# A change to a kernel

A Trainium2 kernel in raw Bass. Each change is traced through the code before it is run; then its result is given, and at the end why.

## The inputs

The reference program's inputs, by name, type and shape:

~~~text
x: float32 [6250, 128]
src: int32 [100000]
dst: int32 [100000]
L0_gnn_W: float32 [128, 128]
L0_gnn_att_src: float32 [8, 16]
L0_gnn_att_dst: float32 [8, 16]
L0_gnn_bias: float32 [128]
L0_gnn_bn_gamma: float32 [128]
L0_gnn_bn_beta: float32 [128]
L1_gnn_W: float32 [128, 128]
L1_gnn_b: float32 [128]
L1_gnn_gamma: float32 [128]
L1_gnn_beta: float32 [128]
L2_gnn_W_pre: float32 [256, 128]
L2_gnn_b_pre: float32 [128]
L2_gnn_W_post: float32 [1664, 128]
L2_gnn_b_post: float32 [128]
L2_gnn_W_lin: float32 [128, 128]
L2_gnn_b_lin: float32 [128]
L2_gnn_gamma: float32 [128]
L2_gnn_beta: float32 [128]
L3_gnn_W_l: float32 [128, 128]
L3_gnn_b_l: float32 [128]
L3_gnn_W_r: float32 [128, 128]
L3_gnn_b_r: float32 [128]
L3_gnn_att: float32 [128]
L3_gnn_bias: float32 [128]
~~~

## The kernel

This version passes the check below. Parts that the changes do not touch are left out, as marked.

~~~python
import concourse.bass as bass
from concourse import mybir
from contextlib import ExitStack
import math
F32, I32, BF16 = mybir.dt.float32, mybir.dt.int32, mybir.dt.bfloat16
ALU, ACT, AX = mybir.AluOpType, mybir.ActivationFunctionType, mybir.AxisListType
P = 128
D = 128
N = 6250
E = 100000
TILES = -(-N // P)
LAST = N - (TILES - 1) * P
# ... lines 13 to 17 left out
STEPS = GROUPS * GROUP
IT = -(-(STEPS + GROUP) // P)
SPAD = IT * P
SLOTS = GROUP * P
BIG = 1e38
HEADS, HF = 8, 16
LN_EPS = BN_EPS = STD_EPS = 1e-5
SOFTMAX_EPS = 1e-16
SLOPE = 0.2
AVG_LOG = math.log(17.0)
SRC_ROWS = 125
SRC_COLS = E // SRC_ROWS
PICKS = -(-CHUNKS // GROUP)
PICKED = PICKS * GROUP
RING = 16
COUNTED = GROUP
COUNTS = SRC_COLS // COUNTED
CH = 4
NCH = -(-TILES // CH)
PNA_PARTS = 13
# ... lines 38 to 43 stand in the diff
        g[name] = ctx.enter_context(nc.sbuf_tensor(name, shape, dt))
    g["gathered"] = [ctx.enter_context(nc.semaphore(f"gathered{b}")) for b in range(4)]
    g["rows_gathered"] = [16 * IT, 0, 0, 0]
    g["picked"] = [ctx.enter_context(nc.semaphore(f"picked{r}")) for r in range(4)]
    sb("eye", [P, P], F32)
    sb("iota_row", [P, P], F32)
    sb("iota_col", [P, 1], F32)
    sb("ones", [P, P], F32)
    sb("mhalf", [P, P], F32)
    sb("loc", [P, SPAD], F32)
    sb("src_idx", [P, SPAD], I32)
    sb("chunk_src", [P, PICKED], I32)
    sb("rows", [65, SPAD], I32)
    g["tile_row"], g["slot_row"] = g["rows"][0:1, :], g["rows"][32:33, :]
    g["batch_row"] = g["rows"][64:65, 0:GROUPS]
    sb("rs_out", [P, TILES], F32)
    sb("cnt", [P, TILES], F32)
    sb("X", [P, TILES, D], F32)
    sb("end_idx", [P, TILES], I32)
    sb("norms", [P, 6], F32)
# ... lines 64 to 67 left out
    sb("W2", [D, 2 * D], F32)
# ... lines 69 to 71 left out
    sb("W3", [D, 2 * D + 1], F32)
    sb("b3", [P, 2 * D + 1], F32)
# ... lines 74 to 92 left out
def wait(eng, sem, value):
    if isinstance(value, int) and value <= 0:
        return
    eng.wait_ge(sem, value)
# ... lines 97 to 141 left out
def build_steps(nc, g, x, src, dst, w, H0, XPA, lo_f, hi_f):
    with ExitStack() as ctx:
        def sb(name, shape, dt):
            return ctx.enter_context(nc.sbuf_tensor(name, shape, dt))
        sem = Semaphores(nc, g, "")
        CN = 3
# ... lines 148 to 161 left out
        before = sb("before", [P, IT, SPAD], BF16)
# ... lines 163 to 192 left out
        HT = sb("HT", [P, 2, CN * P], F32)
# ... lines 194 to 209 left out
        weight_loads = [
# ... lines 211 to 213 left out
            (g["W2"][:, 0:D], w["L2_gnn_W_pre"][D:2 * D, :]), (g["W2"][:, D:2 * D], w["L2_gnn_W_pre"][0:D, :]),
            (g["b_pre"][:], w["L2_gnn_b_pre"].partition_broadcast(P)),
            (g["W3"][:, 0:D], w["L3_gnn_W_l"]), (g["W3"][:, D + 1:2 * D + 1], w["L3_gnn_W_r"]),
            (g["b3"][:, 0:D], w["L3_gnn_b_l"].partition_broadcast(P)),
            (g["b3"][:, D + 1:2 * D + 1], w["L3_gnn_b_r"].partition_broadcast(P)),
# ... lines 219 to 264 left out
        def piece(c):
            return slice(c * XCN * CN, (c + 1) * XCN * CN)
        def own_tiles(j):
            return slice(j * CN, min((j + 1) * CN, TILES))
        def own_width(j):
            return min((j + 1) * CN, TILES) - j * CN
        def root_tiles(i):
            return slice(i * RT, min((i + 1) * RT, TILES))
        with nc.Block() as block:
            @block.gpsimd
            def _(pool):
# ... lines 276 to 290 left out
                def root(i):
                    rows = rstd[:, root_tiles(i)]
                    pool.wait_ge(n_var, i + 1)
                    pool.tensor_scalar(rows, row_mv[:, root_tiles(i), 1], 1.0, LN_EPS, ALU.mult, ALU.add).then_inc(n_scaled, 1)
                    pool.wait_ge(n_scaled, i + 1)
                    pool.tensor_tensor(rows, rows, g["mhalf"][:, 0:rows.shape[1]], ALU.pow).then_inc(n_root, 1)
# ... lines 297 to 363 left out
            def _(act):
# ... lines 365 to 373 left out
                def columns_of(j):
                    act.wait_ge(n_turned, j + 1)
                    wait(act, n_product, j - 1)
                    cols = slice(0, own_width(j) * P)
                    nc.scalar.copy(HT[:, j % 2, cols], ps_t[:, j % 2, cols]).then_inc(n_ht, 1)
                def products_of(j):
                    act.wait_ge(n_product, j + 1)
                    nc.scalar.copy(XPA[:, own_tiles(j), :], (ps_p, ps_o)[j % 2][:, 0:own_width(j) * NC0].rearrange("p (u n) -> p u n", n=NC0)).then_inc(n_xpa, 1)
                act.wait_ge(w_turned, 1)
                nc.scalar.copy(WT[:], ps_t[:, 0, 0:P]).then_inc(wt_in, 1)
                act.wait_ge(w_product, 1)
                nc.scalar.copy(g["W0"][:, D:NC0], ps_t[:, 2, 0:2 * HEADS]).then_inc(w_done, 1)
                for j in range(NCN + 2):
# ... lines 387 to 390 left out
                    if j >= 2:
                        products_of(j - 2)
# ... lines 393 to 395 left out
            def _(dve):
# ... lines 397 to 461 left out
                then(V.tensor_tensor(tile_c[:], iota_p[:], chunk_f[:], ALU.subtract))
                then(V.tensor_scalar(tile_c[:], tile_c[:], float(TILES - 1), float(P), ALU.min, ALU.mult))
                for h in range(2):
                    cols = slice(h * HALF, (h + 1) * HALF)
                    ins = V.tensor_tensor(tile_f[:, cols], iota_s[0:1, cols], ps_c[0:1, h, 0:HALF], ALU.subtract)
# ... lines 467 to 487 left out
                V.tensor_tensor(locp[:], ef[:, :, P:2 * P], V_tile, ALU.subtract).then_inc(turned, 1)
# ... lines 489 to 503 left out
                def cols(k):
                    return slice(k * P, (k + 1) * P)
                for k in range(IT):
                    dve.wait_ge(edges_turned, k + 1)
                    wide = slice(k * P, min((k + 1) * P, PICKED))
# ... lines 509 to 533 left out
            def _(pe):
# ... lines 535 to 551 left out
                def project(j):
                    pe.wait_ge(n_ht, j + 1)
                    wait(pe, n_xpa, j - 1)
                    for u in range(own_width(j)):
                        ins = nc.tensor.matmul((ps_p, ps_o)[j % 2][:, u * NC0:(u + 1) * NC0], HT[:, j % 2, u * P:(u + 1) * P],
# ... lines 557 to 591 left out
def per_feature(v, tiles=TILES):
    return v.unsqueeze(1).to_broadcast([P, tiles, v.shape[1]])
class ResidualNorm:
    def __init__(self, nc, g, ctx, name, norm, ch, products, rows_ring, residual=True):
        self.nc, self.g, self.ch, self.residual = nc, g, ch, residual
        self.n = -(-TILES // ch)
        self.R = rows_ring
        def sb(n, shape, dt=F32):
            return ctx.enter_context(nc.sbuf_tensor(name + n, shape, dt))
# ... lines 601 to 612 left out
        self.H = sb("H", [P, rows_ring, ch, D])
        self.TB = ctx.enter_context(nc.psum_tensor(name + "TB", [P, 2, 512], F32))
        self.TP = None
        if products:
            self.HT = sb("HT", [P, 2, ch, P])
# ... lines 618 to 621 left out
        self.col_mean = sem("col_mean")
        self.col_var = sem("col_var")
        self.col_root = sem("col_root")
        self.col_step = sem("col_step")
        self.col_ready = sem("col_ready")
        self.applied = sem("applied")
        self.tb_done = sem("tb_done")
        self.x_in = sem("x_in")
        self.row_stats = sem("row_stats")
        self.row_var = sem("row_var")
        self.scaled = sem("scaled")
        self.root = sem("root")
        self.nmr_done = sem("nmr_done")
        self.h_done = sem("h_done")
        self.xh_done = sem("xh_done")
        self.turned = sem("turned")
        self.ht_in = sem("ht_in")
        self.product = sem("product")
        self.taken = sem("taken")
    def tiles(self, j):
# ... lines 642 to 647 stand in the diff
        act.wait_ge(self.ut_turned, j + 1)
        self.nc.scalar.activation(self.UT[:, self.cols(j)], self.TB[:, j % 2, 0:self.width(j) * P], ACT.Identity,
                                  bias=bias).then_inc(self.ut_in, 1)
    def column_stats(self, dve, j):
        lo = j * self.ch * P
        dve.wait_ge(self.ut_in, j + 1)
        self.nc.vector.bn_stats(self.cs[:, j, :], self.UT[:, lo:min(N, lo + self.ch * P)]).then_inc(self.col_stats, 1)
    def column_scale(self, dve):
        V = self.nc.vector
        dve.wait_ge(self.col_stats, self.n)
        V.bn_aggr(self.cmv[:], self.cs[:].rearrange("p k s -> p (k s)")).then_inc(self.col_mean, 1)
        dve.wait_ge(self.col_root, 1)
        V.tensor_tensor(self.scl[:], self.ccol[:], self.gamma, ALU.mult).then_inc(self.col_step, 1)
        dve.wait_ge(self.col_step, 1)
        V.scalar_tensor_tensor(self.shf[:], self.cmv[:, 0:1], -1.0, self.scl[:], ALU.mult, ALU.mult).then_inc(self.col_step, 1)
        dve.wait_ge(self.col_step, 2)
        V.tensor_tensor(self.shf[:], self.shf[:], self.beta, ALU.add).then_inc(self.col_ready, 1)
    def column_root(self, pool):
        pool.wait_ge(self.col_mean, 1)
        pool.tensor_scalar(self.ccol[:], self.cmv[:, 1:2], 1.0, BN_EPS, ALU.mult, ALU.add).then_inc(self.col_var, 1)
# ... lines 668 to 673 left out
    def back(self, pe, j, rows=None):
        pe.wait_ge(self.applied, j + 1)
        wait(pe, self.x_in, j - 1)
        for u in range(self.width(j)):
            t = j * self.ch + u
            out, column = self.TB[:, j % 2, u * P:(u + 1) * P], self.UT[:, t * P:(t + 1) * P]
            if rows is None:
                ins = self.nc.tensor.transpose(out, column, self.g["eye"][:])
            else:
                self.nc.tensor.matmul(out, column, self.g["eye"][:], start=True, stop=False)
                ins = self.nc.tensor.matmul(out, self.g["eye"][:], rows[:, t, :], start=False, stop=True)
# ... lines 685 to 689 left out
    def statistics(self, dve, j):
        V = self.nc.vector
        t0 = j * self.ch
# ... lines 693 to 710 left out
    def normalise(self, act, j):
        act.wait_ge(self.nmr_done, j + 1)
        if self.residual:
            wait(act, self.xh_done, j - self.R + 1)
        wait(act, self.turned if self.TP is not None else self.taken, j - self.R + 1)
        for u in range(self.width(j)):
            t = j * self.ch + u
            ins = self.nc.scalar.activation(self.H[:, j % self.R, u, :], self.g["X"][:, t, :], ACT.Relu,
                                            bias=self.nmr[:, t:t + 1], scale=self.rstd[:, t:t + 1])
        ins.then_inc(self.h_done, 1)
    def add_rows(self, pool, j):
        X = self.g["X"][:, self.tiles(j), :]
        pool.wait_ge(self.h_done, j + 1)
        pool.tensor_tensor(X, X, self.H[:, j % self.R, 0:self.width(j), :], ALU.add).then_inc(self.xh_done, 1)
    def turn(self, pe, j):
        pe.wait_ge(self.h_done, j + 1)
        wait(pe, self.ht_in, j - 1)
        for u in range(self.width(j)):
            ins = self.nc.tensor.transpose(self.TP[:, j % 2, u * P:(u + 1) * P], self.H[:, j % self.R, u, :], self.g["eye"][:])
        ins.then_inc(self.turned, 1)
# ... lines 731 to 737 stand in the diff
    def __init__(self, eng, sem, before):
        self.eng, self.sem, self.n = eng, sem, before
    def then(self, ins):
        ins.then_inc(self.sem, 1)
        self.n = self.n + 1
        self.eng.wait_ge(self.sem, self.n)
def gather_step(g, pool, table, out, step, gathered):
    pool.indirect_dma_start(out=out, out_offset=None, in_=table,
                            in_offset=bass.IndirectOffsetOnAxis(ap=g["src_idx"][:, step:step + 1], axis=0)).then_inc(gathered, 16)
def onehot_rows(nodes, loc, k):
    return (nodes[:].unsqueeze(1).to_broadcast([P, GROUP, P]),
            loc[:, bass.ds(k * GROUP, GROUP)].unsqueeze(2).to_broadcast([P, GROUP, P]))
def gat_pass(nc, g, table, XPA, ACC, lo_f, hi_f):
    heads, hd, AC = HEADS, HF, ACC.shape[2]
    own_slope, destination = XPA[:, :, D:D + heads], XPA[:, :, D + heads:D + 2 * heads]
    WC = D + heads
    ROWS = GROUP * heads
    CHANGES = GROUP + 2
    with ExitStack() as ctx:
        def sb(n, shape, dt=F32):
            return ctx.enter_context(nc.sbuf_tensor("e_" + n, shape, dt))
        def ps(n, shape):
            return ctx.enter_context(nc.psum_tensor("e_" + n, shape, F32))
# ... lines 761 to 765 left out
        S = sb("S", [P, 2, GROUP, P])
# ... lines 767 to 802 left out
        before, beyond = ET[0:ROWS, 192:193], ET[0:ROWS, 200:201]
# ... lines 804 to 856 left out
        with nc.Block() as block:
# ... lines 858 to 901 left out
            def _(act):
# ... lines 903 to 910 left out
                def squares(k, b, steps):
                    if steps[0] == 0:
                        nc.scalar.copy(LOC[:, b, :], g["loc"][:, bass.ds(k * GROUP, GROUP)]).then_inc(loc_in, 1)
# ... lines 914 to 921 left out
                def weights(k, b):
# ... lines 923 to 925 left out
                    nc.scalar.copy(weight, RH[:, b % 2, :, D:WC]).then_inc(p_done, 1)
                def whole_steps(k, b):
                    wait_alone(act, beyond_done, k - 1, stood)
                    nc.scalar.copy(passed[:, b % 2].rearrange("o d (h s) -> o d h s", h=heads),
# ... lines 930 to 953 left out
            def _(dve):
# ... lines 955 to 961 left out
                c.then(V.tensor_tensor(exact, destination, split[:, :, 0, :], ALU.subtract))
                c.then(V.tensor_copy(split[:, :, 1, :], exact))
                c.then(V.tensor_tensor(exact, exact, split[:, :, 1, :], ALU.subtract))
# ... lines 965 to 970 left out
                for h in range(2):
                    cols = slice(h * STEPS // 2, (h + 1) * STEPS // 2)
# ... lines 973 to 1009 left out
                def maxima(k, b):
# ... lines 1011 to 1017 left out
                    V.scalar_tensor_tensor(drop[:], MF[:, p, 0:1], before, CM[:, 0:1],
                                           ALU.add, ALU.subtract).then_inc(drop_done, 1)
                def differences(k, b):
                    p = b % 2
                    dve.wait_ge(stab_done, k + 1)
                    V.tensor_tensor(DIF[:], SC[:, p], stab, ALU.subtract).then_inc(dif_done, 1)
                    V.tensor_tensor(RH[:, p, :, WC:AC], stab.rearrange("p h s -> p s h"),
                                    has[:, bass.ds(k * GROUP, GROUP)].unsqueeze(2).to_broadcast([P, GROUP, heads]), ALU.mult)
                def weighted_rows(k, b, parts):
                    if parts[0] == 0:
                        dve.wait_ge(p_done, k + 1)
                    for part in parts:
                        steps = slice(part * GROUP // 4, (part + 1) * GROUP // 4)
# ... lines 1031 to 1039 left out
                def rescale(k, tiles):
                    dve.wait_ge(r_done, k + 1)
                    dve.wait_ge(acc_done, CHANGES * k + 1)
                    for cols in (slice(0, D), slice(D, WC)):
                        rows = ACC[:, bass.ds(tiles[0], 1), cols].rearrange("p o (h f) -> p (o h) f", h=heads)
                        V.tensor_tensor(rows, rows, R[:].unsqueeze(2).to_broadcast([P, heads, rows.shape[2]]),
# ... lines 1046 to 1172 left out
def gatv2_pass(nc, g, table, minus_xr, ACC, att):
    AC = D + 1
    HALF = GROUP // 2
    with ExitStack() as ctx:
        def sb(n, shape, dt=F32):
            return ctx.enter_context(nc.sbuf_tensor("v_" + n, shape, dt))
        sem = Semaphores(nc, g, "v_")
        G = sb("G", [P, 4, GROUP, AC + 1])
        XR = sb("XR", [P, TILES, 3, D], BF16)
# ... lines 1182 to 1189 left out
        S = sb("S", [P, 2, GROUP, P])
# ... lines 1191 to 1213 left out
        last_row, before = ROWS[0:1, 160:160 + GROUP], ROWS[0:GROUP, 192:193]
# ... lines 1215 to 1255 left out
        def half(h):
            return slice(h * HALF * P, (h + 1) * HALF * P)
        with nc.Block() as block:
# ... lines 1259 to 1302 left out
            def _(act):
                for j in range(PARTS + 1):
                    if j < PARTS:
                        tiles = slice(j * per, (j + 1) * per)
                        nc.scalar.copy(XR[:, tiles, 0, :], minus_xr[:, tiles, :]).then_inc(high_split, 1)
                    if j >= 1:
                        tiles = slice((j - 1) * per, j * per)
                        act.wait_ge(acc_done, j)
                        nc.scalar.copy(XR[:, tiles, 1, :], minus_xr[:, tiles, :]).then_inc(middle_split, 1)
# ... lines 1312 to 1320 left out
                def destinations(k, h):
                    wait_alone(act, nx_done, 2 * k + h + 1, stood)
                    wait_alone(act, lz_done, 2 * (k - 1) + h + 1, stood)
                    nc.scalar.copy(NXS[:, half(h)], NX[:]).then_inc(nxs_done, 1)
# ... lines 1325 to 1329 left out
                def weighted_rows(k, b):
                    wait_alone(act, r_done, k, stood)
                    wait_alone(act, weights_done, k + 1, stood)
                    nc.scalar.copy(PW[:], NX[:, 0:2 * GROUP]).then_inc(pw_done, 1)
# ... lines 1334 to 1353 left out
            def _(dve):
# ... lines 1355 to 1359 left out
                for j in range(PARTS + 1):
                    if j < PARTS:
                        tiles = slice(j * per, (j + 1) * per)
                        dve.wait_ge(high_split, j + 1)
                        V.tensor_tensor(minus_xr[:, tiles, :], minus_xr[:, tiles, :], XR[:, tiles, 0, :], ALU.subtract).then_inc(acc_done, 1)
                    if j >= 1:
                        tiles = slice((j - 1) * per, j * per)
                        dve.wait_ge(middle_split, j)
                        ins = V.tensor_tensor(XR[:, tiles, 2, :], minus_xr[:, tiles, :], XR[:, tiles, 1, :], ALU.subtract)
# ... lines 1369 to 1376 left out
                def larger(k, h):
# ... lines 1378 to 1380 left out
                    V.tensor_tensor(LZ[:, half(h)], GT[:, half(h)], NXS[:, half(h)], ALU.max).then_inc(lz_done, 1)
# ... lines 1382 to 1403 left out
                def maxima(k, b):
# ... lines 1405 to 1409 left out
                    V.scalar_tensor_tensor(drop[:], MF[:, c, 0:1], before, CM[:, 0:1], ALU.add, ALU.subtract).then_inc(drop_done, 1)
                    V.tensor_tensor(DIF[:], scores, CM[:], ALU.subtract).then_inc(dif_done, 1)
# ... lines 1412 to 1459 left out
            def _(pe):
                def tiles_of(k):
                    return load_tiles(nc, mybir.EngineType.PE, g["tile_row"], k * GROUP, GROUP)
                def destinations(k, b, tiles, h):
# ... lines 1464 to 1467 left out
                    for s in range(HALF):
                        step = h * HALF + s
                        for part in range(3):
                            ins = nc.tensor.matmul(NX[:, s * P:(s + 1) * P],
                                                   XR[:, bass.ds(tiles[step], 1), part, :].rearrange("p o d -> p (o d)"),
# ... lines 1473 to 1552 left out
def sum_pass(nc, g, table, ACC, w):
# ... lines 1554 to 1557 left out
    with ExitStack() as ctx:
        sem = Semaphores(nc, g, name)
        G = ctx.enter_context(nc.sbuf_tensor(name + "G", [P, RING * GROUP, AC], F32))
        S = ctx.enter_context(nc.sbuf_tensor(name + "S", [P, 2, GROUP, P], F32))
# ... lines 1562 to 1584 left out
        with nc.Block() as block:
# ... lines 1586 to 1594 left out
            def _(act):
# ... lines 1596 to 1598 left out
                for q in range(BATCHES):
# ... lines 1600 to 1602 left out
                    nc.scalar.copy(WT[:, 0:turned, :], FUSED[:, 0:turned * P].rearrange("p (u n) -> p u n", n=P)).then_inc(wt_in, 1)
                    act.wait_ge(w_product, q + 1)
                    if q == BATCHES - 1:
                        nc.scalar.activation(g["W3"][:, D:D + 1], FUSED[:, 4 * P - 3:4 * P - 2], ACT.Copy, scale=SLOPE)
                        nc.scalar.activation(g["b3"][:, D:D + 1], FUSED[:, 4 * P - 2:4 * P - 1], ACT.Copy, scale=SLOPE)
                        nc.scalar.activation(g["b_fused"][:], FUSED[:, 4 * P - 1:4 * P], ACT.Identity, bias=b_lin[:])
                    nc.scalar.copy(g["WF"][:, batch(q).start:batch(q).stop, :], FUSED[:, 0:width * D].rearrange("p (u d) -> p u d", d=D)).then_inc(w_done, 1)
# ... lines 1610 to 1640 left out
            def _(pe):
                pe.wait_ge(weights_in, 16 * 4)
                for q in range(BATCHES):
# ... lines 1644 to 1646 left out
                    if q == BATCHES - 1:
                        ins = nc.tensor.transpose(FUSED[:, len(batch(q)) * P:(len(batch(q)) + 1) * P], g["W3"][:, 0:D], g["eye"][:])
# ... lines 1649 to 1670 left out
class PnaFinish:
    def __init__(self, nc, g, ctx, XR):
        self.nc, self.g = nc, g
        flat = XR[:].rearrange("p t d -> p (t d)")
# ... lines 1675 to 1683 left out
    def ends_of_tile(self, pool, j, u, t, rows=(STEPS + 1) * P):
        pool.indirect_dma_start(out=self.LH[:, j % PNA_RING, u].rearrange("p m d -> p (m d)"), out_offset=None, in_=self.g["ends2"][0:rows, :],
                                in_offset=bass.IndirectOffsetOnAxis(ap=self.g["end_idx"][:, t:t + 1], axis=0)).then_inc(self.lh_in[j % PNA_RING], 16)
    def own_rows(self, sp, j):
        tiles = slice(j * PNA_CP, min((j + 1) * PNA_CP, TILES))
# ... lines 1689 to 1693 left out
        V = self.nc.vector
# ... lines 1695 to 1700 left out
def moments_pass(nc, g, table, extremes, ACC, fin):
    name = "m_"
    Q = 4
    PAIRS = GROUP // 2
    with ExitStack() as ctx:
        def sb(n, shape, dt=F32):
            return ctx.enter_context(nc.sbuf_tensor(name + n, shape, dt))
# ... lines 1708 to 1710 left out
        S = sb("S", [P, 2, GROUP, P])
# ... lines 1712 to 1743 left out
        stored = [[sem(f"stored{c}{q}") for q in range(PAIRS)] for c in range(2)]
# ... lines 1745 to 1758 left out
        with nc.Block() as block:
            @block.gpsimd
            def _(pool):
# ... lines 1762 to 1780 left out
                for c in range(2):
                    for q in range(PAIRS):
                        pool.wait_ge(stored[c][q], 16 * (GROUPS // 2 - 2))
# ... lines 1784 to 1786 left out
            def _(sp):
                clear_retired(g, sp)
                rows = extremes.rearrange("(s p) c -> p s c", p=P)
                def masks(k, b):
                    sp.dma_start(MS[:, b, :], g["row_start"][bass.ds(k * SLOTS, SLOTS)].partition_broadcast(P)).then_inc(masks_in[b], 16)
                def body(k, i, b):
# ... lines 1793 to 1795 left out
                    for q in range(PAIRS):
                        sp.wait_ge(xb_done, PAIRS * k + q + 1)
                        sp.dma_start(rows[:, bass.ds(k * GROUP + 2 * q + 1, 2), :], XB[:, b % 2, q]).then_inc(stored[b % 2][q], 16)
# ... lines 1799 to 1801 left out
                sp.dma_start(rows[:, 0, :], zero[:]).then_inc(zero_stored, 16)
# ... lines 1803 to 1806 left out
                for c in range(2):
                    for q in range(PAIRS):
                        sp.wait_ge(stored[c][q], 16 * (GROUPS // 2))
            @block.scalar
            def _(act):
# ... lines 1812 to 1819 left out
                def back(k, i, b):
                    for q in range(PAIRS):
                        wait_alone(act, bk_done, PAIRS * k + q + 1, stood)
                        if not (isinstance(k, int) and k < 2):
                            wait_alone(act, stored[b % 2][q], 16 * (2 * i + b // 2), stood)
                        nc.scalar.copy(XB[:, b % 2, q], BK[:, q % 2, :].rearrange("p (s c) -> p s c", s=2)).then_inc(xb_done, 1)
                def onehots(k, b):
                    nc.scalar.copy(LOC[:, b % 2, :], g["loc"][:, bass.ds(k * GROUP, GROUP)]).then_inc(loc_in, 1)
# ... lines 1828 to 1850 left out
            def _(dve):
# ... lines 1852 to 1865 left out
                def rows_of_ends():
# ... lines 1867 to 1881 left out
                    c.then(V.tensor_tensor(upto_tile[:], upto_tile[:], sums_f[:, 1, :], ALU.subtract))
# ... lines 1883 to 1908 left out
            def _(pe):
# ... lines 1910 to 1951 left out
                for m, rows in enumerate((not_later, all_ones)):
                    ins = nc.tensor.matmul(UPTO[:, m].rearrange("p c t -> p (c t)"), rows[:], digits[:].rearrange("p c t -> p (c t)"),
# ... lines 1954 to 1961 left out
def gat_to_gcn(nc, g, ACC, XPA, H0):
    with ExitStack() as ctx:
        def sb(n, shape):
            return ctx.enter_context(nc.sbuf_tensor("f0_" + n, shape, F32))
        st = ResidualNorm(nc, g, ctx, "r0_", 0, CH, False, 4)
        sem = st.sem
        T = sb("T", [P, TILES, D])
# ... lines 1969 to 1977 left out
        stored = sem("stored")
        with nc.Block() as block:
# ... lines 1980 to 1989 left out
            def _(sp):
                clear_retired(g, sp)
                rows = g["tab1"].rearrange("(t p) d -> p t d", p=P)
                for j in range(st.n):
                    sp.wait_ge(st.taken, j + 1)
                    sp.dma_start(rows[:, st.tiles(j), :], T[:, st.tiles(j), :]).then_inc(stored, 16)
                sp.wait_ge(stored, 16 * st.n)
# ... lines 1997 to 2009 left out
            def _(pe):
                for j in range(st.n):
                    wait(pe, st.ut_in, j - 1)
                    pe.wait_ge(own_scaled, j + 1)
                    for u in range(st.width(j)):
                        t = j * CH + u
# ... lines 2016 to 2022 left out
            def _(dve):
# ... lines 2024 to 2031 left out
                c.then(V.tensor_tensor(r[:], r[:], mx[:], ALU.subtract))
                c.then(V.tensor_tensor(es, es, mx[:], ALU.subtract))
# ... lines 2034 to 2039 left out
                def by_head(rows, weight, j, done):
                    heads = rows[:, st.tiles(j), 0:D].rearrange("p t (h f) -> p t h f", h=HEADS)
# ... lines 2042 to 2051 left out
                for j in range(st.n + 3):
                    if j < st.n:
                        st.add(dve, j)
                        st.statistics(dve, j)
                    if 0 <= j - 1 < st.n:
                        st.shift(dve, j - 1)
                    i = j - 3
                    if i >= 0:
                        dve.wait_ge(st.h_done, i + 1)
                        V.tensor_tensor(T[:, st.tiles(i), :], st.H[:, i % st.R, 0:st.width(i), :],
                                        g["rs_out"][:, st.tiles(i)].unsqueeze(2).to_broadcast([P, st.width(i), D]),
                                        ALU.mult).then_inc(st.taken, 1)
        sem.retire()
def gcn_to_pna(nc, g, ACC):
    with ExitStack() as ctx:
        def sb(n, shape, dt=F32):
            return ctx.enter_context(nc.sbuf_tensor("f1_" + n, shape, dt))
        st = ResidualNorm(nc, g, ctx, "r1_", 1, CH, True, 4)
        sem = st.sem
        AT = sb("AT", [P, 2, CH * P])
        HTF = sb("HTF", [P, TILES, P])
        B = sb("B", [P, TILES, D])
# ... lines 2074 to 2079 stand in the diff
        a_turned = sem("a_turned")
        at_in = sem("at_in")
        b_in = sem("b_in")
        stored = sem("stored")
        with nc.Block() as block:
            @block.gpsimd
            def _(pool):
                pool.wait_ge(counted, 2)
                for j in range(st.n):
                    rs = rs_in[:, st.tiles(j)]
                    pool.tensor_tensor(rs, rs, g["mhalf"][:, 0:st.width(j)], ALU.pow).then_inc(rs_root, 1)
                st.column_root(pool)
                for j in range(st.n + 2):
                    if j < st.n:
                        st.row_root(pool, j)
                    if j >= 2:
                        st.add_rows(pool, j - 2)
            @block.sync
            def _(sp):
                clear_retired(g, sp)
                tab2, own = (g[n].rearrange("(t p) d -> p t d", p=P) for n in ("tab2", "own2"))
                for j in range(st.n):
                    tl = st.tiles(j)
                    sp.wait_ge(st.ht_in, j + 1)
                    sp.dma_start(g["ht2"][:, st.cols(j)], HTF[:, tl, :].rearrange("p t n -> p (t n)")).then_inc(stored, 16)
                    sp.wait_ge(b_in, j + 1)
                    sp.dma_start(tab2[:, tl, :], B[:, tl, :]).then_inc(stored, 16)
                    sp.wait_ge(st.taken, j + 1)
                    sp.dma_start(own[:, tl, :], PD[:, tl, :]).then_inc(stored, 16)
                sp.wait_ge(stored, 16 * 3 * st.n)
            @block.scalar
            def _(act):
                for j in range(st.n + 1):
                    if j < st.n:
                        act.wait_ge(a_turned, j + 1)
                        wait(act, st.ut_turned, j - 1)
                        nc.scalar.copy(AT[:, j % 2, 0:st.width(j) * P], st.TP[:, j % 2, 0:st.width(j) * P]).then_inc(at_in, 1)
                    if j >= 1:
                        st.columns_in(act, j - 1, g["b1"][:])
                for j in range(st.n + 4):
                    if j < st.n:
                        st.apply(act, j)
                    if 0 <= j - 2 < st.n:
                        st.normalise(act, j - 2)
                    if 0 <= j - 3 < st.n:
                        st.turned_in(act, j - 3, HTF[:, st.tiles(j - 3), :])
# ... lines 2126 to 2132 stand in the diff
                    if j < st.n:
                        pe.wait_ge(rows_scaled, j + 1)
                        wait(pe, at_in, j - 1)
                        for u in range(st.width(j)):
                            ins = nc.tensor.transpose(st.TP[:, j % 2, u * P:(u + 1) * P], ACC[:, j * CH + u, 0:D], g["eye"][:])
                        ins.then_inc(a_turned, 1)
                    i = j - 1
                    if i >= 0:
                        pe.wait_ge(at_in, i + 1)
                        wait(pe, st.ut_in, i - 1)
                        nc.tensor.matmul(st.TB[:, i % 2, 0:st.width(i) * P], g["W1"][:], AT[:, i % 2, 0:st.width(i) * P],
                                         start=True, stop=True).then_inc(st.ut_turned, 1)
                for j in range(st.n + 3):
                    if j < st.n:
                        st.back(pe, j)
                    if 0 <= j - 2 < st.n:
                        st.turn(pe, j - 2)
                    i = j - 3
                    if i >= 0:
# ... lines 2152 to 2161 stand in the diff
                V = nc.vector
                V.tensor_copy(g["cnt"][:], ACC[:, :, D]).then_inc(counted, 1)
                V.tensor_scalar(rs_in[:], ACC[:, :, D], 1.0, None, ALU.max).then_inc(counted, 1)
                for j in range(st.n + 3):
                    if j < st.n:
                        rows = ACC[:, st.tiles(j), 0:D]
                        dve.wait_ge(rs_root, j + 1)
                        V.tensor_tensor(rows, rows, rs_in[:, st.tiles(j)].unsqueeze(2).to_broadcast([P, st.width(j), D]),
                                        ALU.mult).then_inc(rows_scaled, 1)
                    if j >= 3:
                        st.column_stats(dve, j - 3)
                st.column_scale(dve)
                for j in range(st.n + 4):
                    if j < st.n:
                        st.add(dve, j)
                        st.statistics(dve, j)
                    if 0 <= j - 1 < st.n:
# ... lines 2179 to 2186 stand in the diff
    CP = PNA_CP
    RING = PNA_RING
    PARTS = 13
    URING = 3
    with ExitStack() as ctx:
        def sb(n, shape, dt=F32):
            return ctx.enter_context(nc.sbuf_tensor("f2_" + n, shape, dt))
        st = ResidualNorm(nc, g, ctx, "r2_", 2, CP, True, 3, residual=False)
        sem = st.sem
        mean, sq, T = ACC[:, :, 0:D], ACC[:, :, D:2 * D], ACC[:, :, 0:D + 1]
        OWN, LH = fin.OWN, fin.LH
        HR = sb("HR", [P, RING, CP * P])
        M2 = sb("M2", [P, 2, CP, D])
        HP = sb("HP", [P, 2, 4, P])
        T0 = sb("T0", [P, 2, D])
        U = sb("U", [P, URING, D])
        s1, s2, has, rd = fin.s1, fin.s2, fin.has, fin.rd
        OP = ctx.enter_context(nc.psum_tensor("f2_OP", [P, 4, 512], F32))
        own_in, lh_in = fin.own_in, fin.lh_in
        hr_in = [sem(f"hr_in{b}") for b in range(RING)]
        meaned = sem("meaned")
        scaled = sem("scaled2")
        owned = sem("owned")
        squared = sem("squared")
        varied = sem("varied")
        clipped = sem("clipped")
        rooted = sem("rooted")
        lh_added = sem("lh_added")
        added = sem("added")
        p_turned = sem("p_turned")
        hp_in = sem("hp_in")
        p_product = sem("p_product")
        t0_in = sem("t0_in")
        second = sem("second")
        u_done = sem("u_done")
# ... lines 2222 to 2227 stand in the diff
                for j in range(PNA_AHEAD, st.n):
                    wait(pool, p_turned, upto[j - RING] if j >= RING else 0)
                    for u in range(st.width(j)):
                        fin.ends_of_tile(pool, j, u, j * CP + u)
                st.column_root(pool)
                for j in range(st.n):
                    st.row_root(pool, j)
            @block.sync
            def _(sp):
                clear_retired(g, sp)
                for j in range(st.n):
                    w = st.width(j)
                    if j >= RING:
                        sp.wait_ge(added, j - RING + 1)
                        sp.wait_ge(lh_added, j - RING + 1)
                        sp.wait_ge(p_product, upto[j - RING])
                        fin.own_rows(sp, j)
# ... lines 2245 to 2252 stand in the diff
                def square(j):
                    act.wait_ge(meaned, j + 1)
                    wait(act, varied, j - 1)
                    nc.scalar.activation(M2[:, j % 2, 0:st.width(j), :], mean[:, st.tiles(j), :], ACT.Square).then_inc(squared, 1)
                def root(j):
                    act.wait_ge(clipped, j + 1)
                    nc.scalar.activation(sq[:, st.tiles(j), :], sq[:, st.tiles(j), :], ACT.Sqrt).then_inc(rooted, 1)
                def parts_in(t):
                    act.wait_ge(p_turned, t + 1)
                    wait(act, p_product, t - 1)
                    nc.scalar.copy(HP[:, t % 2], st.TP[:, t % 2, :].rearrange("p (a n) -> p a n", a=4)).then_inc(hp_in, 1)
                def first_term(t):
                    act.wait_ge(p_product, t + 1)
                    wait(act, u_done, t - 1)
                    nc.scalar.copy(T0[:, t % 2], OP[:, t % 2, 0:D]).then_inc(t0_in, 1)
                def columns_in(j):
                    act.wait_ge(u_turned, upto[j])
                    nc.scalar.activation(st.UT[:, st.cols(j)], st.TB[:, j % 2, 0:st.width(j) * P], ACT.Identity,
                                         bias=g["b_fused"][:]).then_inc(st.ut_in, 1)
                for j in range(2):
                    square(j)
                    root(j)
                for t in range(TILES):
                    j = t // CP
# ... lines 2277 to 2279 left out
                    if t % CP == 0 and j + 2 < st.n:
                        square(j + 2)
                    if t % CP == 1 and j >= 2:
                        columns_in(j - 2)
                    if t % CP == 2 and j + 2 < st.n:
                        root(j + 2)
                first_term(TILES - 1)
                for j in range((TILES - 2) // CP - 1, st.n):
# ... lines 2288 to 2296 left out
            def _(pe):
                def turn(t):
                    j, u = t // CP, t % CP
# ... lines 2300 to 2307 left out
                def multiply(t):
                    j, u = t // CP, t % CP
# ... lines 2310 to 2313 left out
                    for a in range(4):
                        nc.tensor.matmul(OP[:, t % 2, 0:3 * D].rearrange("p (r d) -> p r d", r=3), HP[:, t % 2, a, :],
                                         g["WF"][:, 1 + a:PARTS:4, :], start=(a == 0), stop=False)
                    nc.tensor.matmul(OP[:, t % 2, 0:D], HR[:, j % RING, u * P:(u + 1) * P], g["WF"][:, 0, :],
                                     start=False, stop=True).then_inc(p_product, 1)
                def turn_out(t):
                    j, u = t // CP, t % CP
                    pe.wait_ge(u_done, t + 1)
                    if u == 0:
                        wait(pe, st.ut_in, j - 1)
                    nc.tensor.transpose(st.TB[:, j % 2, u * P:(u + 1) * P], U[:, t % URING], g["eye"][:]).then_inc(u_turned, 1)
                for t in range(TILES + 3):
                    if t < TILES:
                        turn(t)
                    if 0 <= t - 1 < TILES:
                        multiply(t - 1)
                    if t >= 3:
                        turn_out(t - 3)
                for j in range(st.n + 3):
                    if j < st.n:
                        st.back(pe, j)
                    if 0 <= j - 2 < st.n:
                        st.turn(pe, j - 2)
# ... lines 2337 to 2349 stand in the diff
                def by_tile(v, j):
                    return v[:, st.tiles(j)].unsqueeze(2).to_broadcast([P, st.width(j), D])
                def moments(j):
                    tl, w = st.tiles(j), st.width(j)
                    V.tensor_tensor(mean[:, tl, :], mean[:, tl, :], by_tile(rd, j), ALU.mult).then_inc(meaned, 1)
                    V.tensor_tensor(sq[:, tl, :], sq[:, tl, :], by_tile(rd, j), ALU.mult).then_inc(scaled, 1)
                    own = OWN[:, j % RING, 0:w, :]
                    dve.wait_ge(own_in[j % RING], 16 * (j // RING + 1))
                    V.tensor_tensor(own, own, by_tile(has, j), ALU.mult).then_inc(owned, 1)
                def deviations(j):
                    tl, w = st.tiles(j), st.width(j)
                    dve.wait_ge(squared, j + 1)
                    dve.wait_ge(scaled, j + 1)
                    V.tensor_tensor(sq[:, tl, :], sq[:, tl, :], M2[:, j % 2, 0:w, :], ALU.subtract).then_inc(varied, 1)
                    dve.wait_ge(owned, j + 1)
                    V.tensor_tensor(mean[:, tl, :], mean[:, tl, :], OWN[:, j % RING, 0:w, :], ALU.add).then_inc(added, 1)
                    dve.wait_ge(varied, j + 1)
                    V.tensor_scalar(sq[:, tl, :], sq[:, tl, :], 0.0, STD_EPS, ALU.max, ALU.add).then_inc(clipped, 1)
                def ends_of_runs(j):
                    w = st.width(j)
# ... lines 2370 to 2373 left out
                def other_terms(t):
                    dve.wait_ge(t0_in, t + 1)
                    V.scalar_tensor_tensor(T0[:, t % 2], OP[:, t % 2, D:2 * D], s1[:, t:t + 1], T0[:, t % 2], ALU.mult, ALU.add).then_inc(second, 1)
                    wait(dve, u_turned, t - URING + 1)
                    dve.wait_ge(second, t + 1)
                    V.scalar_tensor_tensor(U[:, t % URING], OP[:, t % 2, 2 * D:3 * D], s2[:, t:t + 1], T0[:, t % 2],
# ... lines 2380 to 2383 left out
                    ends_of_runs(j)
                for t in range(TILES):
                    j = t // CP
                    if t % CP == 0 and j + 2 < st.n:
                        moments(j + 2)
                    if t >= 1:
                        other_terms(t - 1)
                    if t % CP == 1 and j + 2 < st.n:
                        deviations(j + 2)
                        ends_of_runs(j + 2)
                    if t % CP == 2 and j >= 2:
                        st.column_stats(dve, j - 2)
                other_terms(TILES - 1)
                for j in range((TILES - 3) // CP - 1, st.n):
                    st.column_stats(dve, j)
                st.column_scale(dve)
                for j in range(st.n + 4):
                    if j < st.n:
                        st.add(dve, j)
                        st.statistics(dve, j)
# ... lines 2404 to 2416 stand in the diff
        g["loc_end"] = ctx.enter_context(nc.sbuf_tensor("loc_end", [P, SPAD], F32))
        H0 = ctx.enter_context(nc.sbuf_tensor("H0", [P, TILES, D], F32))
        XPA = ctx.enter_context(nc.sbuf_tensor("XPA", [P, TILES, D + 2 * HEADS], F32))
        lo_f = ctx.enter_context(nc.sbuf_tensor("lo_f", [SRC_ROWS, SRC_COLS], BF16))
        hi_f = ctx.enter_context(nc.sbuf_tensor("hi_f", [SRC_ROWS, SRC_COLS], BF16))
        build_steps(nc, g, w["x"], w["src"], w["dst"], w, H0, XPA, lo_f, hi_f)
        ACC = ctx.enter_context(nc.sbuf_tensor("ACC0", [P, TILES, D + 2 * HEADS], F32))
        gat_pass(nc, g, g["tab0"], XPA, ACC, lo_f, hi_f)
        gat_to_gcn(nc, g, ACC, XPA, H0)
def layer_gcn(nc, g, w):
    with ExitStack() as ctx:
        ACC = ctx.enter_context(nc.sbuf_tensor("ACC1", [P, TILES, D + 1], F32))
        sum_pass(nc, g, g["tab1"], ACC, w)
        gcn_to_pna(nc, g, ACC)
def layer_pna(nc, g, XR):
    with ExitStack() as ctx:
        ACC = ctx.enter_context(nc.sbuf_tensor("ACC2", [P, TILES, 2 * D], F32))
        fin = PnaFinish(nc, g, ctx, XR)
        moments_pass(nc, g, g["tab2"], g["ends2"], ACC, fin)
        pna_to_gatv2(nc, g, ACC, XR, fin)
def layer_gatv2(nc, g, XR, out):
    with ExitStack() as ctx:
        sem = Semaphores(nc, g, "z_")
        ACC = ctx.enter_context(nc.sbuf_tensor("ACC3", [P, TILES, D + 1], F32))
        gatv2_pass(nc, g, g["tab3"], XR, ACC, g["att"][:])
# ... lines 2442 to 2446 left out
        stored = sem("stored")
        with nc.Block() as block:
            @block.vector
            def _(dve):
# ... lines 2451 to 2455 left out
                for j in range(NCH):
                    tl = slice(j * CH, min((j + 1) * CH, TILES))
# ... lines 2458 to 2461 left out
                    else:
                        dve.wait_ge(scaled, j)
                        V.tensor_tensor(ACC[:, tl, 1:D + 1], ACC[:, tl, 1:D + 1], per_feature(g["bias3"][:], tl.stop - tl.start), ALU.add).then_inc(divided, 1)
# ... lines 2465 to 2467 left out
            def _(act):
                act.wait_ge(denominators, 2)
                for j in range(1, NCH):
                    for t in range(j * CH, min((j + 1) * CH, TILES)):
# ... lines 2472 to 2474 left out
            def _(sp):
                whole = (TILES - 1) * P
                rows = out[0:whole, :].rearrange("(t p) d -> p t d", p=P)
                for j in range(NCH - 1):
                    sp.wait_ge(out_rows, j + 1)
                    sp.dma_start(rows[:, j * CH:(j + 1) * CH, :], g["X"][:, j * CH:(j + 1) * CH, :]).then_inc(stored, 16)
                sp.wait_ge(out_rows, NCH)
                sp.dma_start(out[whole:N, :], g["X"][0:LAST, TILES - 1, :]).then_inc(stored, 16)
                sp.wait_ge(stored, 16 * NCH)
def gnn_kernel(nc, w, out):
    with ExitStack() as ctx:
# ... lines 2486 to 2488 left out
        with nc.sbuf_tensor("XR3n", [P, TILES, D], F32) as XR:
            layer_pna(nc, g, XR)
            layer_gatv2(nc, g, XR, out)
# ... lines 2492 to 2509 left out
~~~

## The check

Each version is built for the chip and then run in the instruction-level simulator with its race detector on. The run must end, and the outputs must be finite and agree with the reference within bounds. A version can fail by a data race, a semaphore race, a deadlock, NaN or inf, wrong values, a read of memory that it has not written, or a refusal by the build. The simulator fills memory that was never written with NaN and refuses most reads of bytes that still belong to an earlier tile.

## Change 1, to the kernel above

~~~diff
--- before.py
+++ after.py
@@ -38,6 +38,7 @@
 PNA_CP = 3
 PNA_RING = 5
 PNA_AHEAD = 2
+PAIR = 2
 def whole_program_tensors(nc, ctx):
     g = {"retired": None}
     def sb(name, shape, dt):
@@ -642,6 +643,8 @@
         return slice(j * self.ch, min((j + 1) * self.ch, TILES))
     def width(self, j):
         return min((j + 1) * self.ch, TILES) - j * self.ch
+    def products_of(self, j):
+        return -(-min((j + 1) * self.ch, TILES) // PAIR) if j >= 0 else 0
     def cols(self, j):
         return slice(j * self.ch * P, min((j + 1) * self.ch, TILES) * P)
     def columns_in(self, act, j, bias):
@@ -731,7 +734,7 @@
     def turned_in(self, act, j, out=None):
         act.wait_ge(self.turned, j + 1)
         if out is None:
-            wait(act, self.product, j - 1)
+            wait(act, self.product, self.products_of(j - 2))
             out = self.HT[:, j % 2, 0:self.width(j), :]
         self.nc.scalar.copy(out, self.TP[:, j % 2, 0:self.width(j) * P].rearrange("p (u n) -> p u n", n=P)).then_inc(self.ht_in, 1)
 class Count:
@@ -2074,6 +2077,8 @@
         PD = sb("PD", [P, TILES, D])
         rs_in = sb("rs_in", [P, TILES])
         OP = ctx.enter_context(nc.psum_tensor("f1_OP", [P, 2, 2, 512], F32))
+        def product_rows(i, half):
+            return OP[:, i % 2].rearrange("p b (v m d) -> p (b v) m d", v=2, m=2)[:, 0:st.width(i), half, :]
         counted = sem("counted")
         rs_root = sem("rs_root")
         rows_scaled = sem("rows_scaled")
@@ -2126,7 +2131,7 @@
                     i = j - 4
                     if i >= 0:
                         act.wait_ge(st.product, i + 1)
-                        nc.scalar.copy(B[:, st.tiles(i), :], OP[:, i % 2, 0, 0:st.width(i) * D].rearrange("p (u d) -> p u d", d=D)).then_inc(b_in, 1)
+                        nc.scalar.copy(B[:, st.tiles(i), :], product_rows(i, 0)).then_inc(b_in, 1)
             @block.tensor
             def _(pe):
                 for j in range(st.n + 1):
@@ -2152,10 +2157,9 @@
                         pe.wait_ge(st.ht_in, i + 1)
                         wait(pe, b_in, i - 1)
                         wait(pe, st.taken, i - 1)
-                        for half in range(2):
-                            for u in range(st.width(i)):
-                                ins = nc.tensor.matmul(OP[:, i % 2, half, u * D:(u + 1) * D], HTF[:, i * CH + u, :],
-                                                       g["W2"][:, half * D:(half + 1) * D], start=True, stop=True)
+                        for u in range(st.width(i)):
+                            ins = nc.tensor.matmul(OP[:, i % 2, u // 2, (u % 2) * 2 * D:(u % 2 + 1) * 2 * D], HTF[:, i * CH + u, :],
+                                                   g["W2"][:], start=True, stop=True)
                         ins.then_inc(st.product, 1)
             @block.vector
             def _(dve):
@@ -2179,8 +2183,8 @@
                         st.shift(dve, j - 1)
                     i = j - 4
                     if i >= 0:
-                        dve.wait_ge(st.product, i + 1)
-                        V.tensor_tensor(PD[:, st.tiles(i), :], OP[:, i % 2, 1, 0:st.width(i) * D].rearrange("p (u d) -> p u d", d=D),
+                        dve.wait_ge(b_in, i + 1)
+                        V.tensor_tensor(PD[:, st.tiles(i), :], product_rows(i, 1),
                                         per_feature(g["b_pre"][:], st.width(i)), ALU.add).then_inc(st.taken, 1)
         sem.retire()
 def pna_to_gatv2(nc, g, ACC, XR, fin):
@@ -2222,6 +2226,11 @@
         u_turned = sem("u_turned")
         stored = sem("stored")
         upto = [min((j + 1) * CP, TILES) for j in range(st.n)]
+        W = 2 * D + 1
+        def pairs_of(j):
+            return range(st.products_of(j - 1), st.products_of(j)) if 0 <= j < st.n else range(0)
+        def pair_tiles(p):
+            return slice(p * PAIR, min((p + 1) * PAIR, TILES))
         with nc.Block() as block:
             @block.gpsimd
             def _(pool):
@@ -2245,8 +2254,9 @@
                     sp.dma_start(HR[:, j % RING, 0:w * P], g["ht2"][:, st.cols(j)]).then_inc(hr_in[j % RING], 16)
                 rows = g["tab3"].rearrange("(t p) d -> p t d", p=P)
                 for j in range(st.n):
-                    sp.wait_ge(st.taken, j + 1)
-                    sp.dma_start(rows[:, st.tiles(j), :], T[:, st.tiles(j), :]).then_inc(stored, 16)
+                    tiles = slice(pair_tiles(pairs_of(j).start).start, pair_tiles(pairs_of(j).stop - 1).stop)
+                    sp.wait_ge(st.taken, pairs_of(j).stop)
+                    sp.dma_start(rows[:, tiles, :], T[:, tiles, :]).then_inc(stored, 16)
                 sp.wait_ge(stored, 16 * st.n)
             @block.scalar
             def _(act):
@@ -2337,13 +2347,12 @@
                     i = j - 3
                     if i >= 0:
                         pe.wait_ge(st.ht_in, i + 1)
-                        wait(pe, st.taken, i - 1)
-                        for u in range(st.width(i)):
-                            nc.tensor.matmul(OP[:, 2 * (i % 2), u * (D + 1):(u + 1) * (D + 1)], st.HT[:, i % 2, u, :],
-                                             g["W3"][:, 0:D + 1], start=True, stop=True)
-                            ins = nc.tensor.matmul(OP[:, 2 * (i % 2) + 1, u * D:(u + 1) * D], st.HT[:, i % 2, u, :],
-                                                   g["W3"][:, D + 1:2 * D + 1], start=True, stop=True)
-                        ins.then_inc(st.product, 1)
+                        for p in pairs_of(i):
+                            wait(pe, st.taken, p - 1)
+                            tiles = pair_tiles(p)
+                            for t in range(tiles.start, tiles.stop):
+                                ins = nc.tensor.matmul(OP[:, t % 4, 0:W], st.HT[:, t // CP % 2, t % CP, :], g["W3"][:], start=True, stop=True)
+                            ins.then_inc(st.product, 1)
             @block.vector
             def _(dve):
                 V = nc.vector
@@ -2404,13 +2413,14 @@
                     if 0 <= j - 1 < st.n:
                         st.shift(dve, j - 1)
                     i = j - 4
-                    if i >= 0:
-                        w = st.width(i)
-                        dve.wait_ge(st.product, i + 1)
-                        V.tensor_tensor(T[:, st.tiles(i), :], OP[:, 2 * (i % 2), 0:w * (D + 1)].rearrange("p (u d) -> p u d", d=D + 1),
-                                        per_feature(g["b3"][:, 0:D + 1], w), ALU.add)
-                        V.scalar_tensor_tensor(XR[:, st.tiles(i), :], OP[:, 2 * (i % 2) + 1, 0:w * D].rearrange("p (u d) -> p u d", d=D), -1.0,
-                                               per_feature(g["b3"][:, D + 1:2 * D + 1], w), ALU.mult, ALU.subtract).then_inc(st.taken, 1)
+                    for p in pairs_of(i):
+                        tiles = pair_tiles(p)
+                        w = tiles.stop - tiles.start
+                        rows = OP[:, tiles.start % 4:tiles.start % 4 + w, 0:W]
+                        dve.wait_ge(st.product, p + 1)
+                        V.tensor_tensor(T[:, tiles, :], rows[:, :, 0:D + 1], per_feature(g["b3"][:, 0:D + 1], w), ALU.add)
+                        V.scalar_tensor_tensor(XR[:, tiles, :], rows[:, :, D + 1:W], -1.0,
+                                               per_feature(g["b3"][:, D + 1:W], w), ALU.mult, ALU.subtract).then_inc(st.taken, 1)
         sem.retire()
 def layer_gat(nc, g, w):
     with ExitStack() as ctx:
~~~

### Trace

1. Hunks in order.
- `PAIR = 2`: a constant.
- `products_of(j)`: the ceiling of the tiles finished through chunk j over 2, and 0 for a negative j.
- `turned_in`: the wait on `product` goes from `j - 1` to `products_of(j - 2)`. It guards `HT` slot `j % 2`.
- GCN `product_rows`: a view of `f1_OP` [P,2,2,512] as [P, width, D] for one half.
- GCN ACT copy to `B`: reads through that view.
- GCN matmuls: one 256-column product per tile, two tiles to a bank.
- GCN DVE: waits on `b_in` in place of `product`.
- PNA: adds `W = 257`, `pairs_of` and `pair_tiles`.
- PNA sync stores: tiles by pair, waiting `taken >= pairs_of(j).stop`.
- PNA PE: loops over pairs, `OP[:, t % 4, 0:W]`, `HT[:, t // CP % 2, t % CP, :]`, and one `product` increment per pair.
- PNA DVE: one pair at a time, one `taken` per pair.

2. GCN view. A bank holds 512 fp32 = v(2) × m(2) × d(128). The strides are b = 512 and v = 256, so `(b v)` merges into 4 steps of 256. Tile u goes to bank `u // 2` at column `(u % 2) * 256`: u=3 gives bank 1, columns 256:512, which is v=1, b=1, index 3. Half 0 is `W2[:, 0:D]` and half 1 is `W2[:, D:2D]`, as before. The output is 256 columns within one bank. Two `start=True` products share a bank, and the second clears only the bits of the first. Each is a single complete product, so its data stays. The addressing agrees.

3. GCN bank conflict. Do the ACT copy and the DVE add, now reading the same banks, overlap? ACT raises `b_in` at the copy's completion, and DVE now has `dve.wait_ge(b_in, i + 1)`. `b_in` reaches i+1 only after ACT passed `st.product >= i+1`, so the removed `product` wait is implied. PE reuses slot `i % 2` after `wait(pe, b_in, i - 1)` and `wait(pe, st.taken, i - 1)`: for i=2 both need 1, so chunk 0 is fully read. For the last chunk, i=12, width 1: tile 48 only, bank 0 of slot 0, and the view takes `0:1`. No fault here.

4. GCN progress. DVE at j=i+4 waits for ACT's copy, also in ACT's iteration i+4. Before it, ACT needs `turned` and `product` from PE iterations up to i+3 and `nmr_done` from DVE iteration i+3. None of the printed waits leads back to this DVE wait. Parts of `apply` are not printed.

5. PNA numbers. CP=3, TILES=49, st.n=17. `-(-min((j+1)*3, 49) // 2)` is the ceiling: j=0 gives 2, j=1 gives 3, j=2 gives 5, j=3 gives 6, j=14 gives 23, j=15 gives 24, j=16 gives 25. So `pairs_of(0)` = {0, 1}, `pairs_of(1)` = {2}, `pairs_of(2)` = {3, 4}, `pairs_of(16)` = {24}. `pair_tiles(1)` is tiles 2 and 3; `pair_tiles(24)` is tile 48 alone.

6. PSUM in PNA. 257 fp32 is 1028 bytes, inside a 2 KiB bank. Pair p uses banks (2p)%4 and (2p)%4+1, so pair p reuses the banks of p-2. `wait(pe, st.taken, p - 1)` requires pairs 0..p-2 to be taken. For p=4 it needs 3, so pair 2 is taken. The DVE slice `tiles.start % 4` is 0 or 2, so it never passes bank 3. The last pair, start 48, uses bank 0 with w=1. That guard holds.

7. Who writes the new `HT` operand? `HT[:, t // CP % 2, t % CP, :]` is written by ACT's `turned_in`, whose `ht_in` count is j+1 for chunk j. For i=0 PE passes `pe.wait_ge(st.ht_in, i + 1)`, that is 1, and runs both pairs 0 and 1. Pair 1 contains t=3, with t // 3 = 1, so it reads `HT[:, 1, 0, :]`. That is chunk 1, complete only at `ht_in` = 2. Does another wait order it?
- `wait(pe, st.taken, p - 1)` for p=1 is `wait(..., 0)`, which returns at once.
- PE iteration 3 runs `st.back(pe, 3)`, with waits on `applied` 4 and `x_in` 2. Then comes `st.turn(pe, 1)`, with `h_done` 2 and `ht_in` 0, the latter again no wait.
- `turn(1)` raises `turned` to 2 in this same iteration, just before the products. ACT's `turned_in(1)` starts with `act.wait_ge(self.turned, 2)`, so its copy can begin only after that transpose, on another engine. PE does not wait for it.

The Trainium skill, in its architecture overview, says the engines run in parallel and synchronise only through semaphores. So the matmul of tile 3 and ACT's write of `HT` slot 1 are unordered. If the read comes first, slot 1 has not been written at all on this first trip.

8. Middle trip, i=2. PE waits `ht_in >= 3` and runs pairs 3 (tiles 6, 7) and 4 (tiles 8, 9). Tile 9 is chunk 3, slot 1, written at `ht_in` = 4. `turn(3)` waits only for `ht_in >= 2`, and `taken >= 3` speaks of pair 2, whose tiles 4 and 5 belong to chunk 1. Unordered again; an early read would get chunk 1's data. The same comes at each even i through 14, where pair 22 reads tile 45 of chunk 15. Odd i is sound: pair 2 is tiles 4 and 5, both in chunk 1. The last, i=16, reads tile 48 after `ht_in >= 17`.

9. Slot release. Can `turned_in(j)` overwrite rows still needed? For j=2 it waits for `product >= 2`, so tiles 0..3 are done, covering chunk 0. For j=3 it waits for 3, tiles 0..5, covering chunk 1. The ceiling is right for this wait; it is the PE issue point that lacks the later chunk.

10. Possible hang. PE at i=2 needs `taken` 3, from the `product` 3 raised at i=1; DVE takes pair 2 in its iteration 5, after `add(5)`, which needs `back(5)`, issued earlier in PE iteration 5. ACT's `turned_in(j)` in iteration j+3 needs the products of PE iteration j+1. No cycle appears in the printed waits.

11. Stores: j=0 sends tiles 0:4 after `taken >= 2`, j=1 sends 4:6 after 3, and j=16 sends 48:49 after 25. There are 17 stores, matching `16 * st.n`. `rows[:, :, D+1:W]` and `b3[:, D+1:W]` are both 128 wide. SBUF and PSUM allocations do not grow.

12. Weighing. The GCN half, the banks, the stores and the slot release hold. The missing order between ACT's copy of chunk i+1 into `HT` and PE's read of that chunk's first tile exists on every schedule for even i through 14, first at tile 3. A race detector should meet it there. An unwritten read (NaN) at the same instruction is the second possibility, depending on timing. The forecast is a data race on `HT`.

Verdict before the run: it fails with a data race (chance of passing: 4 in 100).

### Result

The version failed with a data race.

~~~text
RaceCondition: Single-core race (core 0)
WRITE(r2_HT) without proper synchronization with prior op READ(r2_HT) which is PE instruction #9431, but this WRITE is only synchronized with PE instructions through #9427.
Prior Instruction I-80508 :  PE Matmult out=[dt.float32@f2_OP_set+1536:[[2048, 128], [1, 257]]] in=[dt.float32@W3_set:[[257, 128], [1, 257]], dt.float32@r2_HT_set+384:[[768, 128], [1, 128]]] start_tensor_calc=True stop_tensor_calc=True tile_size=(128, 128) tile_position=(0, 0)  update:S[r2_product]++1
Current Instruction I-79573 : ACT TensorCopy wait:S[r2_turned]>=2 out=[dt.float32@r2_HT_set+384:[[768, 128], [1, 384]]] in=[dt.float32@r2_TP_set+512:[[1024, 128], [1, 384]]]  update:S[r2_ht_in]++1
~~~

## Trying a fix

Step 7 of the trace found this: PE #9431 is tile 3's product, reading `r2_HT` at +384, slot 1, into bank 3 (+1536), while ACT's copy after `r2_turned` >= 2 writes that slot. PE must await `ht_in` for each pair's last tile; step 8's even trips share the cure.

~~~diff
--- before.py
+++ after.py
@@ -2351,4 +2351,5 @@
                             wait(pe, st.taken, p - 1)
                             tiles = pair_tiles(p)
+                            pe.wait_ge(st.ht_in, (tiles.stop - 1) // CP + 1)
                             for t in range(tiles.start, tiles.stop):
                                 ins = nc.tensor.matmul(OP[:, t % 4, 0:W], st.HT[:, t // CP % 2, t % CP, :], g["W3"][:], start=True, stop=True)
~~~

Pair 1 now needs `ht_in` 2, pair 4 needs 4 and pair 24 needs 17, the final count, so every read follows its copy, and `product` still guards slot reuse. The risk is a deadlock: PE in iteration i+3 now waits for chunk i+1's copy. Its `turn(i + 1)` and `back(i + 3)` are already issued, and the DVE shift needed precedes that iteration's pair work. The ACT loop and `apply` are left out, so some doubt stays. Chance of passing: 88 in 100.

The patched version passed the check.

The pass confirms that `(tiles.stop - 1) // CP + 1` closes the race on every even trip and that the added wait causes no deadlock in the simulator; the patched version was not run on a chip. The patch cures the fault. On odd trips and the last, the outer wait already covers it. On even i through 14, PE now waits for ACT's copy of chunk i+1 before the second pair, and its later work queues behind.

## Why change 1 failed

A write by another engine is ordered before a read only by waits that lead, directly or through other engines, from the completion of that write to the read. The deciding rule, that engines synchronise only through semaphores, is the Trainium skill's; a chip could read the transpose before it is written (not run). The kernel before change 1 read only chunk i after `ht_in` i+1, so its one wait per chunk covered every product behind it.

The trace in hindsight. The forecast was right. Step 7 decided it, and the message names exactly that matmul and that copy. Step 8's recurrence at even i through 14 follows from the code, though the message shows only the first. Step 10 rested partly on left-out lines, since the body of `add` and the PNA calls of `turned_in` are not printed; step 4 likewise for `apply`. The patched version settles, for the simulator only, that the GCN view, bank reuse, slot release and store order give no failure there; it keeps the change's order of pairs. Step 12 named the unwritten read as a second possibility, and the patched version does not have it.

To carry over. When a loop is regrouped so that a group can straddle producer chunks, check that the waits in force before its reads, direct or through another engine, cover the chunk of its last member, and that the release of the slot holding its first member's chunk still waits for the group's reads of that slot.
